# Rework of the routing schedule in a hand-synchronised macaron kernel: rank batches of two, deferred pair places, second-pass gather/scatter order, earlier PE side work, and SBUF repacking

A Trainium2 kernel in raw Bass, reviewed for correctness before it was run.

## The reference

~~~python
import numpy as np
import jax
import jax.numpy as jnp
def _softmax(x, axis=-1):
    return jax.nn.softmax(x, axis=axis)
def _gelu(x):
    return jax.nn.gelu(x, approximate=True)
def _silu(x):
    return jax.nn.silu(x)
def _sigmoid(x):
    return jax.nn.sigmoid(x)
def _layernorm(x, axis=-1, eps=1e-05):
    m = jnp.mean(x, axis=axis, keepdims=True)
    v = jnp.var(x, axis=axis, keepdims=True)
    return (x - m) / jnp.sqrt(v + eps)
def _scatter_add(tgt, idx, src, axis=0):
    return tgt.at[idx].add(src)
def _segment_sum(src, seg, n):
    return jax.ops.segment_sum(src, seg, n)
kernel_name = 'mk_macaron_d1_jaxref_r8_f149ac'
def setup_inputs(seed: int=0):
    np.random.seed(seed)
    _w = jnp.asarray
    def _L0_attn_setup():
        import jax, jax.numpy as jnp
        import numpy as np
        H = 512
        D = H // 4
        key = jax.random.key(seed)
        k1, k2, k3, k4, k5 = jax.random.split(key, 5)
        x = jax.random.normal(k1, (4, 512, H), dtype=jnp.float32)
        s_in = 1.0 / np.sqrt(H)
        Wqkv = jax.random.normal(k2, (H, 3 * D), dtype=jnp.float32) * s_in
        bqkv = jax.random.normal(k3, (3 * D,), dtype=jnp.float32) * 0.01
        Wo = jax.random.normal(k4, (D, H), dtype=jnp.float32) * (1.0 / np.sqrt(D))
        bo = jax.random.normal(k5, (H,), dtype=jnp.float32) * 0.01
        return {'x': x, 'Wqkv': Wqkv, 'bqkv': bqkv, 'Wo': Wo, 'bo': bo}
    _L0_attn_in = _L0_attn_setup()
    def _L0_ffn_setup():
        import jax, jax.numpy as jnp
        import numpy as np
        TOP_K = 2
        key = jax.random.key(seed)
        k0, k1, k2 = jax.random.split(key, 3)
        B, S, D, H, E = (4, 256, 512, 512, 8)
        sc = 1.0 / np.sqrt(D).astype(np.float32)
        x = jax.random.normal(k0, (B, S, D), dtype=jnp.float32)
        W_gate = jax.random.normal(k1, (D, E), dtype=jnp.float32) * sc
        b_gate = jnp.zeros((E,), dtype=jnp.float32)
        W_e = jax.random.normal(k2, (E, D, H), dtype=jnp.float32) * sc
        b_e = jnp.zeros((E, H), dtype=jnp.float32)
        return {'x': x, 'W_gate': W_gate, 'b_gate': b_gate, 'W_e': W_e, 'b_e': b_e}
    _L0_ffn_in = _L0_ffn_setup()
    _d = {'L0_attn_x': _L0_attn_in['x'], 'L0_attn_Wqkv': _L0_attn_in['Wqkv'], 'L0_attn_bqkv': _L0_attn_in['bqkv'], 'L0_attn_Wo': _L0_attn_in['Wo'], 'L0_attn_bo': _L0_attn_in['bo'], 'L0_ffn_W_gate': _L0_ffn_in['W_gate'], 'L0_ffn_b_gate': _L0_ffn_in['b_gate'], 'L0_ffn_W_e': _L0_ffn_in['W_e'], 'L0_ffn_b_e': _L0_ffn_in['b_e']}
    _x0 = _d['L0_attn_x']
    _d['L0_attn_x'] = jax.random.normal(jax.random.fold_in(jax.random.key(seed), 1), (4, 256, 512), dtype=_x0.dtype)
    del _x0
    return _d
def reference(L0_attn_x, L0_attn_Wqkv, L0_attn_bqkv, L0_attn_Wo, L0_attn_bo, L0_ffn_W_gate, L0_ffn_b_gate, L0_ffn_W_e, L0_ffn_b_e):
    def _L0_attn_ref(x, Wqkv, bqkv, Wo, bo):
        import jax, jax.numpy as jnp
        import numpy as np
        H = 512
        D = H // 4
        B, S, C = x.shape
        d = C // 4
        qkv = jnp.einsum('bsc,cf->bsf', x, Wqkv) + bqkv
        qkv = qkv.reshape(B, S, 3, d)
        q, k, v = (qkv[:, :, 0], qkv[:, :, 1], qkv[:, :, 2])
        scale = 1.0 / jnp.sqrt(jnp.float32(d)).astype(x.dtype)
        attn = jnp.einsum('bqd,bkd->bqk', q, k) * scale
        attn = jax.nn.softmax(attn, axis=-1)
        out = jnp.einsum('bqk,bkd->bqd', attn, v)
        return jnp.einsum('bqd,dc->bqc', out, Wo) + bo
    def _L0_ffn_ref(x, W_gate, b_gate, W_e, b_e):
        import jax, jax.numpy as jnp
        import numpy as np
        TOP_K = 2
        logits = x @ W_gate + b_gate
        _, top_idx = jax.lax.top_k(logits, TOP_K)
        y_all = jax.nn.relu(jnp.einsum('bsd,edh->bseh', x, W_e) + b_e)
        y = jnp.take_along_axis(y_all, top_idx[..., None], axis=2)
        return y.mean(axis=2)
    x = L0_attn_x
    x = x + 0.5 * _L0_ffn_ref(_layernorm(x, axis=-1), L0_ffn_W_gate, L0_ffn_b_gate, L0_ffn_W_e, L0_ffn_b_e)
    x = x + _L0_attn_ref(_layernorm(x, axis=-1), L0_attn_Wqkv, L0_attn_bqkv, L0_attn_Wo, L0_attn_bo)
    x = x + 0.5 * _L0_ffn_ref(_layernorm(x, axis=-1), L0_ffn_W_gate, L0_ffn_b_gate, L0_ffn_W_e, L0_ffn_b_e)
    return x
_drawn_inputs = setup_inputs
def setup_inputs(seed=0):
    import zlib
    import numpy as np
    out = dict(_drawn_inputs(seed))
    spreads = {'L0_ffn_b_gate': (0.0, 0.1), 'L0_ffn_b_e': (0.0, 0.1)}
    factors = {'L0_attn_bqkv': 2.964, 'L0_attn_bo': 4.171}
    for name, (base, spread) in spreads.items():
        noise = np.random.default_rng([zlib.crc32(name.encode()), seed]).standard_normal(out[name].shape)
        drawn = base * np.exp(spread * noise) if base else spread * noise
        out[name] = jnp.asarray(drawn.astype(out[name].dtype))
    for name, factor in factors.items():
        out[name] = (out[name] * factor).astype(out[name].dtype)
    return out
~~~

## The kernel before

This version passed the check below.

Parts that the change does not touch are left out, as marked.

~~~python
from contextlib import ExitStack
import concourse.bass as bass
from concourse import mybir
P = 128
ALU = mybir.AluOpType
ACT = mybir.ActivationFunctionType
F32 = mybir.dt.float32
F32R = mybir.dt.float32r
BF16 = mybir.dt.bfloat16
I32 = mybir.dt.int32
U32 = mybir.dt.uint32
AX_X = mybir.AxisListType.X
EPS = 1e-5
TOP_K = 2
def macaron_kernel(nc, x_in, w_qkv, b_qkv, w_o, b_o, w_gate, b_gate, w_e, b_e, out):
    B, S, H = x_in.shape
    E, _, HO = w_e.shape
    D = w_o.shape[0]
    T = B * S
    NT = T // P
    NC = H // P
    TB = S // P
    J = NT * TOP_K
    JB = TB * TOP_K
    NS = T * TOP_K // P + E - 1
    WE = NC * H
    SCALE = float(D) ** -0.5
    HALF_MEAN = 0.5 / TOP_K
    NO_PAIR = 2 * TOP_K * T
    NY = (NS - 1, NS - 2)
    JA = (NT - TB) * TOP_K
    NA = -(-(JA * P - E * (P - 1)) // P)
    OUT = 64
    Q = P // NC
# ... lines 35 to 38 left out
    with ExitStack() as ctx:
        def sb(name, shape, dt=F32, at=ctx):
            return at.enter_context(nc.sbuf_tensor(name, shape, dt))
        def psum(name, shape):
            return ctx.enter_context(nc.psum_tensor(name, shape, F32))
        def sem(name):
            return ctx.enter_context(nc.semaphore(name))
        xn_dram = [nc.dram_tensor(f"xn_dram{f}", [T, H], F32, kind="Internal") for f in range(2)]
        z_dram = [nc.dram_tensor(f"z_dram{f}", [TOP_K * T, H], F32, kind="Internal") for f in range(2)]
        XN = 4
        XG = 3
        YB = 3
        ZB = 2
        MR = 8
        x = sb("x", [P, NT, H])
        whi = sb("whi", [P, E * WE], F32R)
        with ExitStack() as loading:
            raw = sb("raw", [P, E * WE], at=loading)
        wlo = sb("wlo", [P, E * WE], F32R)
        be_bc = sb("be_bc", [P, E * H])
        with ExitStack() as late:
            xg_late = sb("xg_late", [P, XG, H], at=late)
            xt_hi_late = sb("xt_hi_late", [P, 2, H], F32R, at=late)
        wqkv = sb("wqkv", [P, NC, 3 * D])
# ... lines 63 to 68 left out
        stats = sb("stats", [P, MR, 6])
        mv = sb("mv", [P, MR, 2])
        var_eps = sb("var_eps", [P, MR])
        rstd = sb("rstd", [P, MR])
        off = sb("off", [P, MR])
        neg_half = sb("neg_half", [P, TB])
        logit_t = sb("logit_t", [P, S])
        logit = sb("logit", [P, TB, E])
        top = sb("top", [P, TB, 8])
        topi = sb("topi", [P, TB, 8], U32)
        onehot = sb("onehot", [P, NT, TOP_K, E], BF16)
        ident = sb("ident", [P, P])
        before = sb("before", [P, P], BF16)
        ones = sb("ones", [P, P], BF16)
        iota_e = sb("iota_e", [P, E])
        iota_r = sb("iota_r", [P, P], BF16)
        iota_t = sb("iota_t", [P, NS])
        thresh = sb("thresh", [P, E, NT])
        part_id = sb("part_id", [P, 1])
        place_id = sb("place_id", [P, J])
        zeros_e = sb("zeros_e", [P, E])
        place_at = sb("place_at", [P, NT, TOP_K])
        incl = sb("incl", [P, E])
        bounds = sb("bounds", [P, 2, E])
        full = sb("full", [P, E])
        taken = sb("taken", [P, E])
        rank_f = sb("rank_f", [P, J])
        rank_u = sb("rank_u", [P, J], U32)
        slot_r = sb("slot_r", [P, J], U32)
        rank_t = sb("rank_t", [P, J], U32)
        place = sb("place", [P, NS], U32)
        tok = sb("tok", [P, NS], U32)
        eid_f = sb("eid_f", [1, NS])
        eid = sb("eid", [1, NS], I32)
        slot_tiles = sb("slot_tiles", [1, YB, -(-NS // YB)])
        sent_all = sb("sent_all", [1, TOP_K * YB])
        sent = sb("sent", [1, TOP_K * YB], I32)
        nmax = sb("nmax", [P, TB])
        smax = sb("smax", [P, TB])
        psumrow = sb("psumrow", [P, TB])
        pinv = sb("pinv", [P, TB])
        with ExitStack() as shared:
            xn = sb("xn", [P, XN, H], at=shared)
            xt_gate = sb("xt_gate", [P, NC, S], at=shared)
            with ExitStack() as part:
                xn_more = sb("xn_more", [P, NT - XN, H], at=part)
                ntile = sb("ntile", [P, E], at=part)
                excl = sb("excl", [P, E], at=part)
                start_t = sb("start_t", [P, J], at=part)
                slot_t = sb("slot_t", [P, J], at=part)
                place_lo = sb("place_lo", [P, NS], at=part)
                in_tile = sb("in_tile", [P, J, NS], at=part)
                mark = sb("mark", [P, 2, J, NS], BF16, at=part)
                above = sb("above", [P, E, NT], at=part)
                passed = sb("passed", [1, NS, E], at=part)
                row_hot = sb("row_hot", [P, J, P], BF16, at=part)
                picked = sb("picked", [P, NT, TOP_K, E], at=part)
                used = sb("used", [1, TOP_K * YB, -(-NS // YB)], at=part)
                sent_f = sb("sent_f", [1, TOP_K * YB], at=part)
                yrow_late = sb("yrow_late", [P, H], at=part)
            with ExitStack() as part:
                xt_att = sb("xt_att", [P, NC, S], at=part)
                qk = sb("qk", [P, 2, S], at=part)
                v_ring = [sb(f"v{i}", [P, TB, D], at=part) for i in range(2)]
                prob = sb("prob", [P, TB, S], at=part)
                pt = sb("pt", [P, TB, S], at=part)
                ot = prob[:, 0, :]
                z_rows = sb("z_rows", [P, ZB, TOP_K, H], at=part)
            with ExitStack() as part:
                above_a = sb("above_a", [P, E, NT - 1], at=part)
# ... lines 139 to 141 left out
                out_a = sb("out_a", [P, JA], at=part)
                in_tile_a = sb("in_tile_a", [P, JA, NA], at=part)
                mark_a = sb("mark_a", [P, 2, JA, NA], BF16, at=part)
            with ExitStack() as part:
                xt_lo_late = sb("xt_lo_late", [P, 2, H], F32R, at=part)
                ypre_late = sb("ypre_late", [P, 2, H], at=part)
        with ExitStack() as shared:
            xg = sb("xg", [P, XG, H], at=shared)
            xt_hi = sb("xt_hi", [P, 2, H], F32R, at=shared)
            xt_lo = sb("xt_lo", [P, 2, H], F32R, at=shared)
# ... lines 152 to 185 left out
        PE_CONSTS = 2
        CONSTS = 12 + YB
        ATT_LOADS = 5
# ... lines 189 to 268 left out
        LISTS = [(0, NS, J, g_ps), (0, NA, JA, v_ps), (NA, NS - NA, J, g_ps)]
# ... lines 270 to 274 left out
        WARM = [16, 10, 0]
        WARM_ATT = 14
        HI_AHEAD = 10
        LO_AHEAD = 5
        LO_IN_TILE = [2, 2, 2, 2, 1, 2]
        LOAD_AHEAD = 10
# ... lines 281 to 287 left out
        HEADS, STEP = (E, NA), 6
        LOOPS = [(NS - 1 - h) // STEP for h in HEADS]
        REST = [h + n * STEP for h, n in zip(HEADS, LOOPS)]
# ... lines 291 to 294 left out
        def _(sp):
# ... lines 296 to 344 left out
            for k in range(TOP_K):
                wait_scatters(1, k)
                for i in range(0, NT, 2):
                    if k == 0 and i == NT // 2:
                        for s in range(XG):
                            sp.wait_ge(gathered[s], 16 * 2 * slot_uses(XG, s))
                    sp.dma_start(z_half(k, i, 2), z_from(1, k)[:, i:i + 2, :]).then_inc(z_half_in[k][i // 2], 16)
            for i in range(NT):
# ... lines 353 to 358 left out
        def _(pool):
# ... lines 360 to 395 left out
            def deviations(kind, b):
# ... lines 397 to 401 left out
                pool.tensor_tensor(rstd[:, s:s + TB], var_eps[:, s:s + TB], neg_half[:], ALU.pow
                                   ).then_inc(rstd_made, 1)
            def gather(f, t):
                if t >= XG:
                    pool.wait_ge(tp_full, use_no[(f"exp{f}", t - XG)] + 1)
                pool.indirect_dma_start(
                    out=xg_at(f, t % XG), out_offset=None, in_=xn_dram[f][0:T - S if f and t < NA else T, :],
                    in_offset=bass.IndirectOffsetOnAxis(ap=tok[:, t:t + 1], axis=0)
                ).then_inc(gathered[t % XG], 16)
            def scatter(f, t):
                pool.wait_ge(yrow_made, f * NS + t + 1)
                pool.indirect_dma_start(
                    out=z_dram[f][:, :], out_offset=bass.IndirectOffsetOnAxis(ap=place[:, t:t + 1], axis=0),
                    in_=yrow_at(f, t % YB), in_offset=None, bounds_check=TOP_K * T - 1, oob_is_err=False
                ).then_inc(scattered[t % YB], 16)
            def experts(f):
                def listed(n, upto):
                    pool.wait_ge(tok_made, n + 1)
                    for s in range(NT):
                        pool.wait_ge(xn_stored[s], 16 * stores_from(s, upto))
                if f:
                    pool.wait_ge(v_done, B)
                listed(f, norm_no[("g1", NT - TB)] if f else NT)
                for t in range(XG + 1):
                    if f and t == 2:
                        deviations("g1", B - 1)
                    gather(f, t)
                for t in range(NS):
                    if f and t + XG + 1 == NA:
                        listed(2, len(norms))
                    if t + XG + 1 < NS:
                        gather(f, t + XG + 1)
                    scatter(f, t)
            def add_bo(b):
                pool.wait_ge(xn_made, norm_no[("att", min(TB * (b + 2), NT) - 1)] + 1)
                for i in range(TB * b, TB * (b + 1)):
                    pool.tensor_tensor(x[:, i, :], x[:, i, :], bo_bc[:], ALU.add).then_inc(bo_added, 1)
            for b in range(B):
                deviations("g0", b)
# ... lines 441 to 455 left out
        def _(act):
# ... lines 457 to 501 left out
            def experts(f):
                n0 = use_no[(f"exp{f}", 1)] - 1
                def hi_rows(t, full, done):
# ... lines 505 to 507 left out
                    act.activation(xt_hi_at(f, t % 2), tp_ps[(n0 + t) % 2][:], ACT.Copy
                                   ).then_inc(tp_copied, 1)
                def relu(t, made, sent):
                    if t < NY[f]:
                        act.wait_ge(ypre_made, made)
                    else:
                        act.wait_ge(exp_done, f * NS + t + 1)
# ... lines 515 to 553 left out
            def softmax(b):
# ... lines 555 to 558 left out
                for q in range(TB):
                    act.activation(prob[:, q, :], sp_ps[:, q * S:(q + 1) * S], ACT.Exp,
                                   bias=nmax[:, q:q + 1], scale=SCALE,
                                   accum_out=psumrow[:, q:q + 1]).then_inc(prob_made, 1)
            def copy_prob(b):
                act.wait_ge(pt_done, b + 1)
# ... lines 565 to 620 left out
        def _(pe):
# ... lines 622 to 646 left out
                last.then_inc(gate_done, 1)
            def transpose_logits(f, b):
                pe.wait_ge(gate_copied, f * B + b + 1)
                for i in range(TB):
                    last = pe.transpose(logit_ps[:, i, :, :].rearrange("p c q -> p (c q)"),
                                        logit_t[:, i * P:(i + 1) * P], ident[:])
                last.then_inc(logit_done, 1)
            def count(f, b):
                pe.wait_ge(onehot_made, f * B + b + 1)
                if b:
                    pe.wait_ge(rank_read, f * (B + 1) + b)
                elif f:
                    pe.wait_ge(rank_read, B + 1)
                if f and b == B - 1:
                    pe.wait_ge(rank_read, f * (B + 1) + b + 1)
                for i in range(TB * b, TB * (b + 1)):
                    for k in range(TOP_K):
                        pe.matmul(rank[:, i, :], before[:], onehot[:, i, k, :],
                                  start=(i == 0 and k == 0), stop=False, skip_group_check=True)
                        rest = onehot[:, i, k, :].unsqueeze(1).broadcast_to([P, NT - i, E])
                        last = pe.matmul(rank[:, i + 1:NT + 1, :], ones[:], rest,
                                         start=False, stop=(i == NT - 1 and k == TOP_K - 1),
                                         skip_group_check=True)
                last.then_inc(rank_done, 1)
            def token_list(n):
                _, tiles, cols, bank = LISTS[n]
                pe.wait_ge(mark_made, 2 * (n + 1))
                for j in range(cols):
                    if j % JB == 0:
                        pe.wait_ge(row_hot_made, ((n > 0) * J + j) // JB + 1)
                    last = pe.matmul(list_at(tiles, bank), row_hot[:, j, :], marks(n)[1][:, :, j, :],
                                     start=(j == 0), stop=(j == cols - 1))
                last.then_inc(list_done, 1)
                warm_up(WARM[n], sp_ps)
            def experts(f):
                n0 = use_no[(f"exp{f}", 1)] - 1
                def transposes(t, landed, free_sem, free):
                    pe.wait_ge(gathered[t % XG], landed)
                    pe.wait_ge(free_sem, free)
                    for c in range(NC):
                        last = pe.transpose(tp_ps[(n0 + t) % 2][:, c * P:(c + 1) * P],
                                            xg_at(f, t % XG)[:, c * P:(c + 1) * P], ident[:])
                    last.then_inc(tp_full, 1)
                def product(t, tile_no, copied, made, read, between=None):
                    e = pe.value_load(eid[0:1, bass.ds(tile_no, 1)], min_val=0, max_val=E - 1)
                    pe.wait_ge(tp_copied, copied)
                    if read is not None:
                        pe.wait_ge(ypre_made, read)
                    if f == 0 and t < E:
                        pe.wait_ge(hi_made, 2 * (t + 1))
                        pe.wait_ge(lo_made, 2 * (t + 1))
                    n = 0
                    if t >= NY[f]:
                        pe.matmul(y_ps[t % 2][:], ident[:], be_bc[:, bass.ds(e * H, H)], start=True, stop=False)
                        n = 1
                    hi, lo = xt_hi_at(f, t % 2), xt_lo_at(f, t % 2)
                    for rows, w in ((hi, whi), (hi, wlo), (lo, whi)):
                        if rows is lo:
                            if between is not None:
                                between()
                            pe.wait_ge(xt_made, made)
                        for c in range(NC):
                            last = pe.matmul(y_ps[t % 2][:], rows[:, c * P:(c + 1) * P],
                                             w[:, bass.ds(e * WE + c * H, H)],
                                             start=(n == 0), stop=(rows is lo and c == NC - 1))
                            n += 1
                    last.then_inc(exp_done, 1)
                def landed(t):
                    return 16 * (f * slot_uses(XG, t % XG) + t // XG + 1)
                def next_transposes(t):
                    last = use_no[(f"exp{f}", t)] - 2
                    if t >= 2 and last in exp_uses:
                        transposes(t, landed(t), xt_made, exp_uses[last] + 1)
                    else:
                        transposes(t, landed(t), tp_copied, last + 1)
                def inside(t):
                    if f == 0 and t == 0:
                        next_transposes(1)
                    if f and t == 0:
                        transpose_xn("g1", B - 1)
                    if f and t == 1:
                        transpose_logits(1, B - 1)
                    if f and t == 3:
                        token_list(2)
                    if f and t == NA - 1:
                        next_transposes(t + 1)
                def tile(t):
                    if t and t + 1 < NS and not (f and t in (1, NA - 1)):
                        next_transposes(t + 1)
                    product(t, t, use_no[(f"exp{f}", t)] + 1, f * NS + t + 1,
                            f * NY[0] + t - 1 if f or t >= 2 else None, lambda: inside(t))
                    if f and t == 0:
                        next_transposes(1)
                        gate(1, B - 1)
                    if f and t == 1:
                        count(1, B - 1)
                        next_transposes(2)
                next_transposes(0)
                if f == 0:
                    warm_up(3)
# ... lines 747 to 751 left out
                with pe.Fori(0, LOOPS[f]) as r:
                    for j in range(STEP):
                        t = HEADS[f] + j
                        transposes(t + 1, r * (16 * STEP // XG) + landed(t + 1), xt_made,
                                   r * STEP + (f * NS + t))
                        product(t, r * STEP + t, r * STEP + (n0 + t + 1), r * STEP + (f * NS + t + 1),
                                r * STEP + (f * NY[0] + t - 1))
                for t in range(REST[f], NS):
                    tile(t)
# ... lines 761 to 808 left out
            def project_out(b):
                pe.wait_ge(ot_copied, b + 1)
                pe.wait_ge(qk_copied, 2 * (b + 2 if b + 2 < B else b + 1))
                if b:
                    pe.wait_ge(x_att, TB * b)
# ... lines 814 to 879 left out
        def _(dve):
            steps = [0]
            def step(ins):
                steps[0] += 1
                ins.then_inc(dve_step, 1)
                return steps[0]
            def link(ins):
                dve.wait_ge(dve_step, step(ins))
            def moments(kind, b):
                n = norm_no[(kind, TB * b)]
# ... lines 890 to 898 left out
                for i in range(TB):
                    dve.wait_ge(dve_step, read[i])
                    last = step(dve.bn_aggr(mv[:, s + i, :], stats[:, s + i, :]))
                dve.wait_ge(dve_step, last)
# ... lines 903 to 912 left out
            def normalise(kind, b):
                for i in range(TB * b, TB * (b + 1)):
                    n = norm_no[(kind, i)]
                    s = n % MR
                    if last_in_slot(n) is not None:
                        dve.wait_ge(tp_full, use_no[norms[last_in_slot(n)]] + 1)
                        if stores_from(xn_slot(n), n):
                            dve.wait_ge(xn_stored[xn_slot(n)], 16 * stores_from(xn_slot(n), n))
# ... lines 921 to 923 left out
            def choose(f, b):
                m = f * B + b
                dve.wait_ge(logit_done, m + 1)
                dve.tensor_reduce(logit[:], logit_ps[:, :, :, 0:E].rearrange("p t c e -> p t e c"), AX_X, ALU.add
                                  ).then_inc(logit_read, 1)
                dve.wait_ge(logit_read, m + 1)
                tops = [step(dve.max(top[:, i, :], logit[:, i, :])) for i in range(TB)]
                for i in range(TB):
                    dve.wait_ge(dve_step, tops[i])
                    last = step(dve.max_index(topi[:, i, :], top[:, i, :], logit[:, i, :]))
                dve.wait_ge(dve_step, last)
                dve.tensor_tensor(onehot[:, TB * b:TB * (b + 1), :, :],
                                  iota_e[:].unsqueeze(1).unsqueeze(1).broadcast_to([P, TB, TOP_K, E]),
                                  topi[:, :, 0:TOP_K].unsqueeze(3).broadcast_to([P, TB, TOP_K, E]),
                                  ALU.is_equal).then_inc(onehot_made, 1)
                tiles = slice(TB * b, TB * (b + 1))
                for k in range(TOP_K):
                    placed = step(dve.tensor_tensor(place_at[:, tiles, k:k + 1], topi[:, :, k:k + 1],
                                                    topi[:, :, 1 - k:2 - k], ALU.is_gt))
                dve.wait_ge(dve_step, placed)
                step(dve.scalar_tensor_tensor(
                    out=place_at[:, tiles, :], in0=place_at[:, tiles, :], scalar=float(T),
                    in1=place_id[:, pair_columns(b)].rearrange("p (t k) -> p t k", k=TOP_K),
                    op0=ALU.mult, op1=ALU.add))
            def pair_columns(b, n=1):
                return slice(JB * b, JB * (b + n))
            def pick_rank(f, b, n=1):
                tiles = slice(TB * b, TB * (b + n))
                dve.wait_ge(rank_done, f * B + b + n)
                dve.tensor_tensor(picked[:, tiles], onehot[:, tiles],
                                  rank[:, tiles, :].unsqueeze(2).broadcast_to([P, n * TB, TOP_K, E]),
                                  ALU.mult).then_inc(rank_read, n)
            def sum_rank(b, n=1):
                tiles = slice(TB * b, TB * (b + n))
                return dve.tensor_reduce(rank_f[:, pair_columns(b, n)],
                                         picked[:, tiles].rearrange("p t k e -> p (t k) e"), AX_X, ALU.add)
            def rank_to_int(b, n=1):
                return dve.tensor_copy(rank_u[:, pair_columns(b, n)], rank_f[:, pair_columns(b, n)])
            def rank_row(b, n=1):
                return dve.tensor_single_scalar(slot_r[:, pair_columns(b, n)], rank_u[:, pair_columns(b, n)],
                                                P - 1, ALU.bitwise_and)
            def rank_tile(b, n=1):
                return dve.tensor_single_scalar(rank_t[:, pair_columns(b, n)], rank_u[:, pair_columns(b, n)],
                                                P.bit_length() - 1, ALU.logical_shift_right)
            def split_rank(f, b, n=1):
                pick_rank(f, b, n)
                dve.wait_ge(rank_read, f * (B + 1) + b + n)
                link(sum_rank(b, n))
                link(rank_to_int(b, n))
                rank_row(b, n).then_inc(row_made, n)
                step(rank_tile(b, n))
            def row_hots(f, b, n=1):
                dve.wait_ge(row_made, f * B + b + n)
                dve.tensor_tensor(row_hot[:, pair_columns(b, n), :],
                                  iota_r[:].unsqueeze(1).broadcast_to([P, n * JB, P]),
# ... lines 979 to 988 left out
            def count_sent(f):
# ... lines 990 to 998 left out
                if f == 0:
                    dve.tensor_scalar(sent[:], sent_f[:], 16.0, None, ALU.mult).then_inc(sent_made, 1)
                else:
                    link(dve.tensor_scalar(sent_f[:], sent_f[:], 16.0, None, ALU.mult))
                    dve.tensor_tensor(sent[:], sent_f[:], sent_all[:], ALU.add).then_inc(sent_made, 1)
            def in_tiles(n, slots):
# ... lines 1005 to 1010 left out
                dve.tensor_tensor(marks(n)[1][:, 1], marks(n)[0],
                                  place_at[:].rearrange("p t k -> p (t k)")[:, 0:cols].unsqueeze(2)
                                  .broadcast_to([P, cols, tiles]), ALU.mult).then_inc(mark_made, 1)
            def tokens(n):
                first, tiles, _, bank = LISTS[n]
# ... lines 1016 to 1022 left out
            def slots_early():
# ... lines 1024 to 1026 left out
                dve.tensor_tensor(above_a[:], rank[:, NT - TB, :].unsqueeze(2).broadcast_to([P, E, NT - 1]),
                                  thresh[:, :, 1:NT], ALU.is_ge).then_inc(rank_read, 1)
                dve.wait_ge(rank_read, (B + 1) + B)
                rank_step = step(sum_rank(b))
                tile_step = step(dve.tensor_reduce(full[:], above_a[:], AX_X, ALU.add))
                dve.wait_ge(dve_step, rank_step)
                rank_step = step(rank_to_int(b))
                dve.wait_ge(dve_step, tile_step)
                tile_step = step(dve.tensor_tensor_scan(incl[:], full[:], zeros_e[:], 0.0, ALU.add, ALU.add))
                dve.wait_ge(dve_step, rank_step)
                rank_row(b).then_inc(row_made, 1)
                dve.wait_ge(dve_step, tile_step)
                step(dve.tensor_scalar(bounds[:, 0, 1:E], incl[:, 0:E - 1], float(NA), None, ALU.min))
                tile_step = step(dve.tensor_scalar(bounds[:, 1, :], incl[:], float(NA), None, ALU.min))
                rank_step = step(rank_tile(b))
                dve.wait_ge(dve_step, tile_step)
                link(dve.tensor_tensor(picked_a[:], onehots.unsqueeze(2).broadcast_to([P, JA, 2, E]),
                                       bounds[:].unsqueeze(1).broadcast_to([P, JA, 2, E]), ALU.mult))
                link(dve.tensor_reduce(pair_a[:], picked_a[:], AX_X, ALU.add))
                link(dve.tensor_tensor(slot_a[:], pair_a[:, :, 0], rank_t[:, 0:JA], ALU.add))
                link(dve.tensor_tensor(out_a[:], slot_a[:], pair_a[:, :, 1], ALU.is_ge))
                link(dve.scalar_tensor_tensor(out=slot_a[:], in0=out_a[:], scalar=float(OUT), in1=slot_a[:],
                                              op0=ALU.mult, op1=ALU.add))
                in_tiles(1, slot_a[:])
            def leave_early():
                step(dve.tensor_tensor(taken[:], bounds[:, 1, :], bounds[:, 0, :], ALU.subtract))
                link(dve.tensor_scalar(out_a[:], out_a[:], -float(OUT), float(OUT), ALU.mult, ALU.add))
                link(dve.tensor_tensor(rank_t[:, 0:JA], rank_t[:, 0:JA], out_a[:], ALU.add))
            def tile_starts(f):
                pick_rank(f, B - 1)
                dve.tensor_tensor(above[:], rank[:, NT, :].unsqueeze(2).broadcast_to([P, E, NT]),
                                  thresh[:], ALU.is_gt).then_inc(rank_read, 1)
                dve.wait_ge(rank_read, (f + 1) * (B + 1) + f)
                rank_step = step(sum_rank(B - 1))
                tile_step = step(dve.tensor_reduce(ntile[:], above[:], AX_X, ALU.add))
                dve.wait_ge(dve_step, rank_step)
                rank_step = step(rank_to_int(B - 1))
                dve.wait_ge(dve_step, tile_step)
                if f:
                    link(dve.tensor_tensor(full[:], ntile[:], taken[:], ALU.subtract))
                tile_step = step(dve.tensor_tensor_scan(incl[:], full[:] if f else ntile[:], zeros_e[:], 0.0,
                                                        ALU.add, ALU.add))
                dve.wait_ge(dve_step, rank_step)
                rank_row(B - 1).then_inc(row_made, 1)
                dve.wait_ge(dve_step, tile_step)
                tile_step = step(dve.tensor_tensor(excl[:], incl[:], ntile[:], ALU.subtract))
                step(rank_tile(B - 1))
                dve.wait_ge(dve_step, tile_step)
            def slots(f):
                link(dve.tensor_tensor(picked[:], onehot[:], excl[:].unsqueeze(1).unsqueeze(1)
                                       .broadcast_to([P, NT, TOP_K, E]), ALU.mult))
                link(dve.tensor_reduce(start_t[:], picked[:].rearrange("p t k e -> p (t k) e"), AX_X, ALU.add))
                link(dve.tensor_tensor(slot_t[:], start_t[:], rank_t[:], ALU.add))
                in_tiles(2 * f, slot_t[:])
                row_hots(f, B - 1)
            def experts(f):
                n0 = use_no[(f"exp{f}", 1)] - 1
                def lo_rows(t, copied):
                    dve.wait_ge(tp_copied, copied)
                    dve.tensor_tensor(xt_lo_at(f, t % 2), tp_ps[(n0 + t) % 2][:],
                                      xt_hi_at(f, t % 2).bitcast(F32), ALU.subtract).then_inc(xt_made, 1)
                def bias(t, tile_no, done, used):
                    e = dve.value_load(eid[0:1, bass.ds(tile_no, 1)], min_val=0, max_val=E - 1)
                    dve.wait_ge(exp_done, done)
                    if used is not None:
                        dve.wait_ge(yrow_made, used)
                    dve.tensor_tensor(ypre_at(f, t % 2), y_ps[t % 2][:],
                                      be_bc[:, bass.ds(e * H, H)], ALU.add).then_inc(ypre_made, 1)
                halves = list(range(LO_AHEAD, 2 * E)) if f == 0 else []
                def tile(t):
                    if f and t == 1:
                        choose(1, B - 1)
                        tile_starts(1)
                    if f and t == 3:
                        tokens(2)
                        tile_experts(2)
                    if t + 1 < NS:
                        lo_rows(t + 1, n0 + t + 2)
                    if t < NY[f]:
                        bias(t, t, f * NS + t + 1, f * NS + t - 1 if f or t >= 2 else None)
                    if f and t == 1:
                        slots(1)
                    if f and t == 3:
                        count_sent(1)
                    if f == 0 and t < len(LO_IN_TILE):
                        for _ in range(LO_IN_TILE[t]):
                            split_lo(dve, halves.pop(0), lo_made)
                dve.wait_ge(eid_made, f + 1)
                lo_rows(0, use_no[(f"exp{f}", 0)] + 1)
                for t in range(HEADS[f]):
                    if f == 0 and t % (E // 2) == 0:
                        dve.wait_ge(be_in[t // (E // 2)], 16)
                    tile(t)
                    if f and t == NA - 1:
                        dve.wait_ge(eid_made, 3)
                    if f == 0 and t == len(LO_IN_TILE):
# ... lines 1123 to 1133 left out
            def add_z_batch(b):
                tiles = range(TB * b, TB * (b + 1))
                lower = []
                for i in tiles:
                    dve.wait_ge(z_in[i % ZB], 16 * (i // ZB))
                    lower.append(step(dve.tensor_tensor(x[:, i, :], x[:, i, :], z_slot(i)[:, 0, :], ALU.add)))
                for i, done in zip(tiles, lower):
                    dve.wait_ge(dve_step, done)
                    dve.tensor_tensor(x[:, i, :], x[:, i, :], z_slot(i)[:, 1, :], ALU.add).then_inc(x_ffn, 1)
                dve.wait_ge(x_ffn, TB * (b + 1))
            def add_bv(b):
# ... lines 1145 to 1147 left out
                dve.tensor_tensor(v_ring[b % 2][:], v_ps[:, 0:TB * D].rearrange("p (t d) -> p t d", t=TB),
                                  bv_bc[:].unsqueeze(1).broadcast_to([P, TB, D]), ALU.add
                                  ).then_inc(v_made, 1)
            for b in range(B):
                moments("g0", b)
                if b:
                    offsets(b - 1)
            offsets(B - 1)
            dve.wait_ge(const_made, CONSTS)
            choose(0, 0)
            split_lo(dve, 0, lo_made)
            choose(0, 1)
            split_rank(0, 0)
            row_hots(0, 0)
            split_lo(dve, 1, lo_made)
            choose(0, 2)
            split_rank(0, 1)
            row_hots(0, 1)
            choose(0, 3)
            split_rank(0, 2)
            row_hots(0, 2)
            tile_starts(0)
            slots(0)
            tokens(0)
            tile_experts(0)
            for n in range(2, LO_AHEAD):
                split_lo(dve, n, lo_made)
            experts(0)
            for i in range(TB):
                dve.wait_ge(z_first[i][0], 16)
# ... lines 1178 to 1187 left out
            def score_max(b):
# ... lines 1189 to 1191 left out
                link(dve.tensor_reduce(smax[:], sp_ps[:].rearrange("p (q k) -> p q k", q=TB), AX_X, ALU.max))
                dve.tensor_scalar(nmax[:], smax[:], -SCALE, None, ALU.mult).then_inc(nmax_made, 1)
            def invert_sums(b):
                dve.wait_ge(prob_made, TB * (b + 1))
# ... lines 1196 to 1213 left out
                normalise("att", b + 2)
                invert_sums(b)
                add_attention(b)
            b = B - 1
            score_max(b - 1)
            dve.wait_ge(x_att, TB * (b - 1))
            moments("g1", b - 2)
            add_bv(b)
            choose(1, b - 3)
            normalise("g1", b - 2)
            invert_sums(b - 1)
            add_attention(b - 1)
            dve.wait_ge(x_att, TB * b)
            moments("g1", b - 1)
            split_rank(1, b - 3)
            normalise("g1", b - 1)
            choose(1, b - 2)
            score_max(b)
            split_rank(1, b - 2)
            row_hots(1, b - 3, 2)
            choose(1, b - 1)
            slots_early()
            row_hots(1, b - 1)
            invert_sums(b)
            add_attention(b, 0, 1)
            tokens(1)
            add_attention(b, 1)
            dve.wait_ge(x_att, TB * B)
            moments("g1", b)
            tile_experts(1)
            normalise("g1", b)
# ... lines 1245 to 1254 left out
_INS = ['L0_attn_x', 'L0_attn_Wqkv', 'L0_attn_bqkv', 'L0_attn_Wo', 'L0_attn_bo',
        'L0_ffn_W_gate', 'L0_ffn_b_gate', 'L0_ffn_W_e', 'L0_ffn_b_e']
def kernel(**inputs):
# ... lines 1258 to 1263 left out
    for name in _INS:
        a = _np.ascontiguousarray(inputs[name])
        arrays[f"in_{name}_dram"] = a
        args.append(nc.dram_tensor(f"in_{name}_dram", a.shape, _mybir.dt.from_np(a.dtype),
                                   kind="ExternalInput").ap())
    out = nc.dram_tensor("out_0_dram", inputs['L0_attn_x'].shape, _mybir.dt.float32,
# ... lines 1270 to 1274 left out
~~~

## The change

The change shortens the routing phases around the two expert passes. In the first pass ranks are picked for two batches at a time, and the pair places are computed once for all batches from a `topi` that now keeps every tile. In the second pass Pool issues the first three scatters before it waits for the late token list, and PE starts the logit transposes and the late list one weight pass earlier. The larger `topi` is paid for by packing four softmax columns into `soft` and moving `eid_f` into an aliased region.

~~~diff
--- before.py
+++ after.py
@@ -74,9 +74,9 @@
         neg_half = sb("neg_half", [P, TB])
         logit_t = sb("logit_t", [P, S])
         logit = sb("logit", [P, TB, E])
         top = sb("top", [P, TB, 8])
-        topi = sb("topi", [P, TB, 8], U32)
+        topi = sb("topi", [P, NT, 8], U32)
         onehot = sb("onehot", [P, NT, TOP_K, E], BF16)
         ident = sb("ident", [P, P])
         before = sb("before", [P, P], BF16)
         ones = sb("ones", [P, P], BF16)
@@ -97,17 +97,14 @@
         slot_r = sb("slot_r", [P, J], U32)
         rank_t = sb("rank_t", [P, J], U32)
         place = sb("place", [P, NS], U32)
         tok = sb("tok", [P, NS], U32)
-        eid_f = sb("eid_f", [1, NS])
         eid = sb("eid", [1, NS], I32)
         slot_tiles = sb("slot_tiles", [1, YB, -(-NS // YB)])
         sent_all = sb("sent_all", [1, TOP_K * YB])
         sent = sb("sent", [1, TOP_K * YB], I32)
-        nmax = sb("nmax", [P, TB])
-        smax = sb("smax", [P, TB])
-        psumrow = sb("psumrow", [P, TB])
-        pinv = sb("pinv", [P, TB])
+        soft = sb("soft", [P, 4, TB])
+        nmax, smax, psumrow, pinv = (soft[:, i, :] for i in range(4))
         with ExitStack() as shared:
             xn = sb("xn", [P, XN, H], at=shared)
             xt_gate = sb("xt_gate", [P, NC, S], at=shared)
             with ExitStack() as part:
@@ -125,8 +122,9 @@
                 picked = sb("picked", [P, NT, TOP_K, E], at=part)
                 used = sb("used", [1, TOP_K * YB, -(-NS // YB)], at=part)
                 sent_f = sb("sent_f", [1, TOP_K * YB], at=part)
                 yrow_late = sb("yrow_late", [P, H], at=part)
+                eid_f = sb("eid_f", [1, NS], at=part)
             with ExitStack() as part:
                 xt_att = sb("xt_att", [P, NC, S], at=part)
                 qk = sb("qk", [P, 2, S], at=part)
                 v_ring = [sb(f"v{i}", [P, TB, D], at=part) for i in range(2)]
@@ -425,11 +423,17 @@
                 for t in range(XG + 1):
                     if f and t == 2:
                         deviations("g1", B - 1)
                     gather(f, t)
-                for t in range(NS):
-                    if f and t + XG + 1 == NA:
-                        listed(2, len(norms))
+                if f:
+                    for t in range(XG + 1, NA):
+                        gather(f, t)
+                    for t in range(XG):
+                        scatter(f, t)
+                    listed(2, len(norms))
+                    for t in range(NA, 2 * XG + 1):
+                        gather(f, t)
+                for t in range(XG if f else 0, NS):
                     if t + XG + 1 < NS:
                         gather(f, t + XG + 1)
                     scatter(f, t)
             def add_bo(b):
@@ -652,9 +656,12 @@
                                         logit_t[:, i * P:(i + 1) * P], ident[:])
                 last.then_inc(logit_done, 1)
             def count(f, b):
                 pe.wait_ge(onehot_made, f * B + b + 1)
-                if b:
+                if f == 0:
+                    if b >= 2:
+                        pe.wait_ge(rank_read, 2)
+                elif b:
                     pe.wait_ge(rank_read, f * (B + 1) + b)
                 elif f:
                     pe.wait_ge(rank_read, B + 1)
                 if f and b == B - 1:
@@ -686,9 +693,9 @@
                     for c in range(NC):
                         last = pe.transpose(tp_ps[(n0 + t) % 2][:, c * P:(c + 1) * P],
                                             xg_at(f, t % XG)[:, c * P:(c + 1) * P], ident[:])
                     last.then_inc(tp_full, 1)
-                def product(t, tile_no, copied, made, read, between=None):
+                def product(t, tile_no, copied, made, read, between=None, ahead=None):
                     e = pe.value_load(eid[0:1, bass.ds(tile_no, 1)], min_val=0, max_val=E - 1)
                     pe.wait_ge(tp_copied, copied)
                     if read is not None:
                         pe.wait_ge(ypre_made, read)
@@ -704,8 +711,10 @@
                         if rows is lo:
                             if between is not None:
                                 between()
                             pe.wait_ge(xt_made, made)
+                        if w is wlo and ahead is not None:
+                            ahead()
                         for c in range(NC):
                             last = pe.matmul(y_ps[t % 2][:], rows[:, c * P:(c + 1) * P],
                                              w[:, bass.ds(e * WE + c * H, H)],
                                              start=(n == 0), stop=(rows is lo and c == NC - 1))
@@ -723,19 +732,20 @@
                     if f == 0 and t == 0:
                         next_transposes(1)
                     if f and t == 0:
                         transpose_xn("g1", B - 1)
+                    if f and t == NA - 1:
+                        next_transposes(t + 1)
+                def inside_high(t):
                     if f and t == 1:
                         transpose_logits(1, B - 1)
                     if f and t == 3:
                         token_list(2)
-                    if f and t == NA - 1:
-                        next_transposes(t + 1)
                 def tile(t):
                     if t and t + 1 < NS and not (f and t in (1, NA - 1)):
                         next_transposes(t + 1)
                     product(t, t, use_no[(f"exp{f}", t)] + 1, f * NS + t + 1,
-                            f * NY[0] + t - 1 if f or t >= 2 else None, lambda: inside(t))
+                            f * NY[0] + t - 1 if f or t >= 2 else None, lambda: inside(t), lambda: inside_high(t))
                     if f and t == 0:
                         next_transposes(1)
                         gate(1, B - 1)
                     if f and t == 1:
@@ -929,22 +939,23 @@
                 dve.wait_ge(logit_read, m + 1)
                 tops = [step(dve.max(top[:, i, :], logit[:, i, :])) for i in range(TB)]
                 for i in range(TB):
                     dve.wait_ge(dve_step, tops[i])
-                    last = step(dve.max_index(topi[:, i, :], top[:, i, :], logit[:, i, :]))
+                    last = step(dve.max_index(topi[:, TB * b + i, :], top[:, i, :], logit[:, i, :]))
                 dve.wait_ge(dve_step, last)
                 dve.tensor_tensor(onehot[:, TB * b:TB * (b + 1), :, :],
                                   iota_e[:].unsqueeze(1).unsqueeze(1).broadcast_to([P, TB, TOP_K, E]),
-                                  topi[:, :, 0:TOP_K].unsqueeze(3).broadcast_to([P, TB, TOP_K, E]),
+                                  topi[:, TB * b:TB * (b + 1), 0:TOP_K].unsqueeze(3).broadcast_to([P, TB, TOP_K, E]),
                                   ALU.is_equal).then_inc(onehot_made, 1)
-                tiles = slice(TB * b, TB * (b + 1))
+            def places(b, n=1):
+                tiles = slice(TB * b, TB * (b + n))
                 for k in range(TOP_K):
-                    placed = step(dve.tensor_tensor(place_at[:, tiles, k:k + 1], topi[:, :, k:k + 1],
-                                                    topi[:, :, 1 - k:2 - k], ALU.is_gt))
+                    placed = step(dve.tensor_tensor(place_at[:, tiles, k:k + 1], topi[:, tiles, k:k + 1],
+                                                    topi[:, tiles, 1 - k:2 - k], ALU.is_gt))
                 dve.wait_ge(dve_step, placed)
                 step(dve.scalar_tensor_tensor(
                     out=place_at[:, tiles, :], in0=place_at[:, tiles, :], scalar=float(T),
-                    in1=place_id[:, pair_columns(b)].rearrange("p (t k) -> p t k", k=TOP_K),
+                    in1=place_id[:, pair_columns(b, n)].rearrange("p (t k) -> p t k", k=TOP_K),
                     op0=ALU.mult, op1=ALU.add))
             def pair_columns(b, n=1):
                 return slice(JB * b, JB * (b + n))
             def pick_rank(f, b, n=1):
@@ -1052,34 +1063,35 @@
                 step(dve.tensor_tensor(taken[:], bounds[:, 1, :], bounds[:, 0, :], ALU.subtract))
                 link(dve.tensor_scalar(out_a[:], out_a[:], -float(OUT), float(OUT), ALU.mult, ALU.add))
                 link(dve.tensor_tensor(rank_t[:, 0:JA], rank_t[:, 0:JA], out_a[:], ALU.add))
             def tile_starts(f):
-                pick_rank(f, B - 1)
+                n = 1 if f else 2
+                pick_rank(f, B - n, n)
                 dve.tensor_tensor(above[:], rank[:, NT, :].unsqueeze(2).broadcast_to([P, E, NT]),
                                   thresh[:], ALU.is_gt).then_inc(rank_read, 1)
                 dve.wait_ge(rank_read, (f + 1) * (B + 1) + f)
-                rank_step = step(sum_rank(B - 1))
+                rank_step = step(sum_rank(B - n, n))
                 tile_step = step(dve.tensor_reduce(ntile[:], above[:], AX_X, ALU.add))
                 dve.wait_ge(dve_step, rank_step)
-                rank_step = step(rank_to_int(B - 1))
+                rank_step = step(rank_to_int(B - n, n))
                 dve.wait_ge(dve_step, tile_step)
                 if f:
                     link(dve.tensor_tensor(full[:], ntile[:], taken[:], ALU.subtract))
                 tile_step = step(dve.tensor_tensor_scan(incl[:], full[:] if f else ntile[:], zeros_e[:], 0.0,
                                                         ALU.add, ALU.add))
                 dve.wait_ge(dve_step, rank_step)
-                rank_row(B - 1).then_inc(row_made, 1)
+                rank_row(B - n, n).then_inc(row_made, n)
                 dve.wait_ge(dve_step, tile_step)
                 tile_step = step(dve.tensor_tensor(excl[:], incl[:], ntile[:], ALU.subtract))
-                step(rank_tile(B - 1))
+                step(rank_tile(B - n, n))
                 dve.wait_ge(dve_step, tile_step)
             def slots(f):
                 link(dve.tensor_tensor(picked[:], onehot[:], excl[:].unsqueeze(1).unsqueeze(1)
                                        .broadcast_to([P, NT, TOP_K, E]), ALU.mult))
                 link(dve.tensor_reduce(start_t[:], picked[:].rearrange("p t k e -> p (t k) e"), AX_X, ALU.add))
                 link(dve.tensor_tensor(slot_t[:], start_t[:], rank_t[:], ALU.add))
                 in_tiles(2 * f, slot_t[:])
-                row_hots(f, B - 1)
+                row_hots(f, B - (1 if f else 2), 1 if f else 2)
             def experts(f):
                 n0 = use_no[(f"exp{f}", 1)] - 1
                 def lo_rows(t, copied):
                     dve.wait_ge(tp_copied, copied)
@@ -1095,8 +1107,9 @@
                 halves = list(range(LO_AHEAD, 2 * E)) if f == 0 else []
                 def tile(t):
                     if f and t == 1:
                         choose(1, B - 1)
+                        places(B - 1)
                         tile_starts(1)
                     if f and t == 3:
                         tokens(2)
                         tile_experts(2)
@@ -1156,17 +1169,14 @@
             dve.wait_ge(const_made, CONSTS)
             choose(0, 0)
             split_lo(dve, 0, lo_made)
             choose(0, 1)
-            split_rank(0, 0)
-            row_hots(0, 0)
             split_lo(dve, 1, lo_made)
+            split_rank(0, 0, 2)
             choose(0, 2)
-            split_rank(0, 1)
-            row_hots(0, 1)
+            row_hots(0, 0, 2)
             choose(0, 3)
-            split_rank(0, 2)
-            row_hots(0, 2)
+            places(0, B)
             tile_starts(0)
             slots(0)
             tokens(0)
             tile_experts(0)
@@ -1219,20 +1229,23 @@
             dve.wait_ge(x_att, TB * (b - 1))
             moments("g1", b - 2)
             add_bv(b)
             choose(1, b - 3)
+            places(b - 3)
             normalise("g1", b - 2)
             invert_sums(b - 1)
             add_attention(b - 1)
             dve.wait_ge(x_att, TB * b)
             moments("g1", b - 1)
             split_rank(1, b - 3)
             normalise("g1", b - 1)
             choose(1, b - 2)
+            places(b - 2)
             score_max(b)
             split_rank(1, b - 2)
             row_hots(1, b - 3, 2)
             choose(1, b - 1)
+            places(b - 1)
             slots_early()
             row_hots(1, b - 1)
             invert_sums(b)
             add_attention(b, 0, 1)
~~~

## The check

The check is the build for the chip, then a run in the instruction-level simulator with its race detector on. The run must end, and the outputs must be finite and agree with the reference within bounds. The ways it can end:

A. it passes
B. a data race: two accesses to the same memory (SBUF, PSUM or DRAM) that nothing orders, a PSUM bank conflict among them
C. a semaphore race: a wait that different increments can meet, or an increment or clear that is not ordered with a wait and can change what the wait sees
D. deadlock or hang: instructions wait on each other for ever, whether the build finds the cycle, the simulator stops, or the run times out
E. NaN or inf turns up in an output or on the way
F. wrong values: finite, but they differ from the reference by more than the check allows
G. a read of memory that was never written or still holds another tile's data, or an access out of bounds
H. the build refuses the kernel: no space, an operand or instruction that the hardware rules do not allow, or a check of the builder such as low-precision accumulation
I. the chip stops the program with an error

## The review, before the run

Constants: NT=8, TB=2, B=4, J=16, JB=4, NS=23, NA=5, XG=YB=3, NY=(22,21).

**rank_read and the rank bank (pass 0).** `count(0,0)` and `count(0,1)` have no wait on `rank_read`. DVE first reads `rank` in `split_rank(0, 0, 2)`, after `rank_done >= 2`, so no read lies between those counts. That pick adds 2. `count(0,2)` and `count(0,3)` wait for 2, and the next DVE read, `pick_rank(0, 2, 2)`, waits for `rank_done >= 4`. `rank_read` then goes 2, 4, 5, and `tile_starts(0)` waits for 5. `count(1,0)` also waits for 5, and the pass-1 values are unchanged. `rank[:, 0:4]` is final after `count(0,1)`, because later counts write only tiles 4 to 8.

**row_made, row_hot_made.** `row_made` goes 2 then 4, and the waits in `row_hots` are 2 and 4. Two-batch `row_hots` already ran in pass 1, where `token_list` needs four `row_hot_made` increments from three calls.

**PSUM bank overlap.** The Trainium skill's PSUM page makes a bank × quadrant the unit of conflict. If `rank` shared a bank with `logit_ps`, `pick_rank(0,0,2)` could meet `transpose_logits(0,2)`. The old pass 1 already ran `split_rank(1,1)` before `choose(1,2)`. There `transpose_logits` waits only for `gate_copied`, and its input `normalise("g1", 2)` comes earlier on DVE. No visible wait orders the pair, and that version passed, so sharing is unlikely. The allocation itself is not shown.

**DVE/PE cycle in pass 0.** DVE now needs `count(0,1)` before `choose(0,2)`. That count needs only `onehot_made >= 2`, given by `choose(0,1)`. A hang would need hidden PE order to place work that depends on `choose(0,2)` before `count(0,1)`. This is the least certain point, since the PE main sequence is left out.

**Pool order in pass 1.** Gathers run 0–4, then scatters 0–2, `listed(2)`, gathers 5 and 6, then gather t+4 and scatter t from t=3. All 23 of each are issued once. Scatter 2 needs `product(2)`, `bias(2)` and `relu(2)`; none of them needs list 2 or gather 5. List 2 is formed in `product(3)`, whose rows come from gather 3, and tile 4's rows come from gather 4, issued before scatter 0. Transposes for tile 5 sit inside `product(4)`. This closes if ACT does `relu(2)` before `hi_rows(5)`, which a two-slot pipeline implies.

**Work moved in PE `product`.** `ahead()` runs before the `wlo` pass. No wait stood between that point and the old one, so the order against other engines is the same. The other matmuls target other PSUM tensors, as before.

**topi and places.** `choose` waits for its last `max_index` before `places` can read `topi`. `places(0, B)` uses shapes [P,8,1] and [P,8,2] and covers all 16 columns before `in_tiles(0)`. In pass 1 each `places` directly follows its `choose`.

**eid_f alias.** With 32-byte padding it starts near byte 19296 of its part, under the attention part's 20480 bytes, and lands in `z_rows` slot 1, second row. Pass 0 reads it before `eid_made`, and z loads come after scatters that depend on that. `tile_experts(1)` writes it after `add_z_batch` consumed the slot and waited for `x_ffn`. `tile_experts(2)` precedes `count_sent(1)`, so it also precedes the early z half. `yrow_late` is a separate neighbour. `xt_lo_late` and `ypre_late` cover only the first 8 KiB.

**Space.** `topi` grows by 192 bytes. With 32-byte padding, `soft` saves 96 and `eid_f` saves 96, so the top level is level.

**soft.** The four slices are disjoint byte ranges, and slicing a view again has a precedent in `xg_at(...)[:, ...]`. The arithmetic is unchanged, apart from batching.

Chances: A 82%, B 5%, C 2%, D 5%, E 1%, F 2%, G 1%, H 2%, I 0%.

Forecast: A.

## The result

The version passed the check. It also gave the right result on a Trainium2 chip.

## An earlier try

An earlier version of this change produced NaN or inf:

~~~text
NonfiniteError: z_dram1 has 9728 nan elements, 7.421875%
~~~

From that version to this one:

~~~diff
--- before.py
+++ after.py
@@ -1224,30 +1224,33 @@
                 normalise("att", b + 2)
                 invert_sums(b)
                 add_attention(b)
             b = B - 1
             score_max(b - 1)
             dve.wait_ge(x_att, TB * (b - 1))
             moments("g1", b - 2)
             add_bv(b)
             choose(1, b - 3)
+            places(b - 3)
             normalise("g1", b - 2)
             invert_sums(b - 1)
             add_attention(b - 1)
             dve.wait_ge(x_att, TB * b)
             moments("g1", b - 1)
             split_rank(1, b - 3)
             normalise("g1", b - 1)
             choose(1, b - 2)
+            places(b - 2)
             score_max(b)
             split_rank(1, b - 2)
             row_hots(1, b - 3, 2)
             choose(1, b - 1)
+            places(b - 1)
             slots_early()
             row_hots(1, b - 1)
             invert_sums(b)
             add_attention(b, 0, 1)
             tokens(1)
             add_attention(b, 1)
             dve.wait_ge(x_att, TB * B)
             moments("g1", b)
             tile_experts(1)
~~~

## Which parts matter

Each of these was run through the same check:

- the change without its part at lines 78 to 109 (from `topi = sb("topi", [P, TB, 8], U32)`) of the kernel before: was refused by the build ("ValueError: Tensor name 'eid_f' already used (TensorDebugInfo(tensor_name='eid_f', format='NC', shape=VecI64([1, 23]))) /   line 1287, in kernel: macaron_kernel(nc, *args, out) /   line 129, in macaron_kernel: eid_f = sb("eid_f", [1, NS], at=part)")
- the change without its part at lines 1060 to 1099 (from `rank_step = step(sum_rank(B - 1))`) of the kernel before: read memory that it had not written, or went out of bounds ("RuntimeError: Attempt to read data for sbuf tensor rank_t (id: 49) accessed memory that's partially uninitialized")

## Why

**Places and `topi`.** `choose` no longer writes `place_at`; each batch needs to be covered by a `places` call before `in_tiles` reads it. The final version has `places(0, B)` before `tile_starts(0)`. In the second pass, one call follows each `choose`, ahead of `slots_early()` for list 1 and of `slots(1)` for list 2.

The earlier try shows the slip. It differs only in lacking the second-pass calls for batches 0, 1 and 2. Tiles 0 to 5 of `place_at` then kept first-pass values, and `in_tiles` multiplied its marks by them.

It failed with `z_dram1 has 9728 nan elements, 7.421875%`. That is 19 rows of 512 within an access of 131072 elements, or 256 rows, which is the size of one `z_half(k, i, 2)` load. Stale places should still name both rows of a token, because the two `is_gt` results are complementary. What goes stale is which of the two pairs belongs in which half.

The likely reading is that a pair of the higher expert went to the half that `wait_scatters(1, k)` releases earlier, so its row was loaded before its scatter. The bodies of `wait_scatters` and most of `count_sent` are not printed, so this is inference.

**Rank in pairs, first pass.** `pick_rank(f, B - n, n)` takes batches 2 and 3, so every later rank step needs the same `n`. The run without lines 1060 to 1099 kept the paired pick but summed and split only batch 3. By its range it also left out the paired `row_hots` and the second-pass `places(B - 1)`, both of which come after the read that stopped it. Columns 8 to 11 of `rank_t` were never written, and the run stopped with `rank_t (id: 49) accessed memory that's partially uninitialized`. The first full read is `start_t[:], rank_t[:]` in `slots`. By count, `row_made` would also have stopped at 3 against a wait for 4 in `row_hots`; that is not run.

**`rank_read`.** The first-pass increments are 2, 2 and 1. `count(0, 2)` and `count(0, 3)` wait for 2, and `tile_starts(0)` waits for 5. Keeping the old wait of `b` would let `count(0, 1)` wait for an increment that only comes after `rank_done` reaches 2. That would be a hang (not run).

**Pool order.** In the second pass PE reaches the list product inside product 3, and `next_transposes(5)` inside product 4. Pool issues gathers 0 to 4 and scatters 0 to 2 before `listed(2, len(norms))`. None of these needs list 2. Had scatter 4 come before gather 5, Pool would wait for product 4 while product 4 waited for gather 5 (not run).

**Earlier PE work.** `ahead()` runs once, before the `(hi, wlo)` pass. `transpose_logits(1, B - 1)` and `token_list(2)` were already issued inside the same products, and they keep their own waits on `gate_copied` and `mark_made`. The passing run covers this placement.

**Aliased storage.** By the printed shapes, `eid_f` falls in the second row of `z_rows` slot 1. `add_z_batch` waits for `x_ffn` after reading that slot, and `tile_experts(1)` follows on the same engine. The race detector reported nothing.

**Not settled.** The run without lines 78 to 109 stopped on the duplicate name `eid_f`. It therefore says nothing about the wider `topi`, about `soft` or about space. The pass of the whole change covers each of those.

## On a chip

This version gave the right result on a Trainium2 chip, so for that run nothing is left open. A simulator pass alone leaves real engine timing open: the Trainium skill's PSUM page says the hardware neither arbitrates nor stalls when two engines meet in one bank and quadrant, and colliding reads can return wrong data. How often the chip run was repeated is not shown.

## The review in hindsight

The forecast was right. Two steps carried it. One was the count "`rank_read` then goes 2, 4, 5, and `tile_starts(0)` waits for 5", together with `row_made` at 2 then 4. The other was "In pass 1 each `places` directly follows its `choose`". The earlier try broke at the second of these. The run with a part left out broke on unwritten columns of `rank_t`, in the same two-batch chain, which the review followed by its counts and not by its columns.

The hang it named as least certain, the first-pass order of DVE and PE, did not occur. Its argument that `count(0,1)` needs only `onehot_made >= 2` was the right one.

One thing was left unsaid. It checked, rightly, that the `places` calls were present, but did not say what stale `place_at` values would do. Its 1% for NaN fits a version that has every call; the earlier try, which lacked three, ended in NaN, probably through rows of `z_dram1` read before they were written. Following `place_at` through `in_tiles` to the scatter and then to `z_half` would have shown how much depends on those three short calls.

## What to carry to other kernels

When work is split out of a helper so that it can be batched, list every caller of the old helper in every pass and check that each still gets the new call before its first reader. A buffer that survives from an earlier pass hides the omission as stale values, and the failure can appear far away, as in `z_dram1`.

When a step is widened to n batches, carry n through every later step of the chain; one step left at a single batch can leave columns unwritten or stale, or a semaphore count short.
